# A change to a kernel

A Trainium2 kernel in raw Bass. Each change is traced through the code before it is run; then its result is given, and at the end why.

## The inputs

The reference program's inputs, by name, type and shape:

~~~text
x: float32 [128, 32, 256]
ctx_1024: float32 [128, 257, 256]
L0_xattn_Wq: float32 [256, 256]
L0_xattn_bq: float32 [256]
L0_xattn_Wk: float32 [256, 256]
L0_xattn_bk: float32 [256]
L0_xattn_Wv: float32 [256, 256]
L0_xattn_bv: float32 [256]
L0_attn_Wq: float32 [128, 256]
L0_attn_bq: float32 [128]
L0_attn_Wk: float32 [128, 256]
L0_attn_bk: float32 [128]
L0_attn_Wv: float32 [128, 256]
L0_attn_bv: float32 [128]
L0_attn_Wo: float32 [256, 128]
L0_attn_bo: float32 [256]
L0_ffn_w1: float32 [1024, 256]
L0_ffn_w2: float32 [256, 1024]
L1_xattn_wq: float32 [16, 16, 16]
L1_xattn_bq: float32 [16, 16]
L1_xattn_wk: float32 [16, 16, 16]
L1_xattn_bk: float32 [16, 16]
L1_xattn_wv: float32 [16, 16, 16]
L1_xattn_bv: float32 [16, 16]
L1_xattn_wo: float32 [256, 256]
L1_xattn_bo: float32 [256]
L1_attn_Wq: float32 [256, 256]
L1_attn_bq: float32 [256]
L1_attn_Wk: float32 [256, 256]
L1_attn_bk: float32 [256]
L1_attn_Wv: float32 [256, 256]
L1_attn_bv: float32 [256]
L1_ffn_router_w: float32 [8, 256]
L1_ffn_w1: float32 [8, 256, 1024]
L1_ffn_w2: float32 [8, 1024, 256]
~~~

## The kernel

This version passes the check below. Parts that the changes do not touch are left out, as marked.

~~~python
from contextlib import ExitStack
import numpy as np
import concourse.bass as bass
from concourse import mybir
F32 = mybir.dt.float32
BF16 = mybir.dt.bfloat16
U32 = mybir.dt.uint32
I32 = mybir.dt.int32
ALU = mybir.AluOpType
ACT = mybir.ActivationFunctionType
AX = mybir.AxisListType.X
P = 128
S = 32
NB = P // S
D = 256
H = D // P
KEYS = 257
KT = (KEYS - 1) // P
HD = 128
HEADS = 16
DH = D // HEADS
G = 4
HG = HEADS // G
GD = HG * DH
FF = 1024
FK = FF // P
EXP = 8
TOPK = 2
EPS = 1e-5
MAGIC = 1.5 * 2.0 ** 23
MASKED = -1e30
LNS = 6
CONSTS = ["ident", "causal", "band", "head_of_col", "head_of_dim", "fold", "before", "ones", "rev8", "trash", "row", "eids"]
WIDTH = {"ident": P, "causal": P, "band": P, "head_of_col": D, "head_of_dim": HG, "fold": S, "before": P,
         "ones": P, "rev8": EXP, "trash": TOPK, "row": 1, "eids": EXP}
FULL = ["x0_Wq_T", "x0_Wk_T", "x0_Wv", "x1_woT", "a1_Wq", "a1_Wk", "a1_Wv"]
ROWS = ["x0_bv", "a0_bo", "x1_bo", "a1_bv"]
COLS = ["x0_bq", "x1_bq", "x1_bv", "a1_bq", "a1_bk"]
class Signal:
    def __init__(self, handle, per):
        self.handle, self.per = handle, per
    def at(self, r, k):
        return r * self.per + k
def build(nc, t_in, out):
# ... lines 45 to 48 left out
    blocks = tokens * TOPK // P + EXP
    assert blocks % 2 == 0 and rounds % 2 == 0 and blocks <= P
    xres = nc.dram_tensor("xres", [rounds, 2, P, D], F32).ap()
    xnorm = nc.dram_tensor("xnorm", [rounds, 2, P, D], F32).ap()
    xrows = nc.dram_tensor("xrows", [blocks + TOPK, P, D], F32).ap()
    yrows = nc.dram_tensor("yrows", [blocks + TOPK, P, D], F32).ap()
    top = ExitStack()
    with top:
        def sem(name, stack=top):
            return stack.enter_context(nc.semaphore(name))
        def sig(name, per):
            return Signal(sem(name), per)
        def sb_in(stack):
            return lambda name, shape, dt=F32: stack.enter_context(nc.sbuf_tensor(name, shape, dt))
        keep = sb_in(top)
        const = {n: keep("c_" + n, [P, WIDTH[n]]) for n in CONSTS}
        ident = const["ident"]
        logits = keep("logits", [P, tiles, EXP])
        ps = top.enter_context(nc.psum_tensor("ps", [P, 8, 512], F32))
# ... lines 68 to 76 left out
def stack_phase(nc, ctx, t_in, const, logits, ps, consts_loaded, zero, xrows, yrows, xres, xnorm, rounds, sem, sig, sb):
    ident = const["ident"]
# ... lines 79 to 103 left out
    def pair(name, shape, dt=F32):
        return [sb(f"{name}{j}", shape, dt) for j in (0, 1)]
# ... lines 106 to 144 left out
    NW = len(FULL) + len(ROWS) + len(COLS) + 3 + 1 + 3 + 3 + 1 + 2
# ... lines 146 to 152 left out
    LN = 2 * LNS
# ... lines 154 to 157 left out
    SM = 2 * 3
# ... lines 159 to 165 left out
    y_ps = sig("block_out_in_psum", 6)
    am_raw, am_ok, qs_inv, qs_ok, dq_ok = sig("absmax_raw", 4), sig("absmax_ready", 4), sig("absmax_inverted", 4), sig("quant_scale_ready", 4), sig("dequant_ready", 4)
    qr_ok, qz_ok, qT_ps, qT_ok = sig("scaled_rounded", 4), sig("quantised", 4), sig("quantisedT_in_psum", 4), sig("quantisedT_ready", 4)
    up_ps, hid_ok, dn_ps = sig("up_in_psum", 2), sig("hidden_ready", 2), sig("down_in_psum", 2)
    qb_ok = sig("query_blocks_ready", 2)
    U = 2 * NB
# ... lines 172 to 175 left out
    lg_ps, lg_ok = sig("logits_in_psum", 2), sig("logits_saved", 2)
    def W(eng, s, r, k):
        eng.wait_ge(s.handle, s.at(r, k))
    def ap(t):
        return t if isinstance(t, bass.AP) else t[:]
    def bank(j, b):
        return ps[:, 4 * j + b, :]
    def halves(ap):
        return ap[:, 0:H * P].rearrange("p (h t) -> p h t", h=H)
    with nc.Block() as block:
        @block.sync
        def _(sp):
            for n in CONSTS:
                sp.dma_start(const[n][:], t_in["c_" + n]).then_inc(consts_loaded, 16)
            for n in FULL:
                sp.dma_start(full[n][:], t_in[n].rearrange("(h p) d -> p h d", p=P)).then_inc(wload, 16)
            for n in ROWS:
                sp.dma_start(rows[n][:], t_in[n].partition_broadcast(P)).then_inc(wload, 16)
            for n in COLS:
                sp.dma_start(cols[n][:], t_in[n]).then_inc(wload, 16)
            for n, buf in a0_qkv.items():
                sp.dma_start(buf[:], t_in[n].rearrange("(h p) d -> p h d", p=P)).then_inc(wload, 16)
            sp.dma_start(a0_woT[:], t_in["a0_woT"]).then_inc(wload, 16)
            for n, buf in a0_col.items():
                sp.dma_start(buf[:], t_in[n]).then_inc(wload, 16)
            for n, buf in bd.items():
                sp.dma_start(buf[:], t_in[n]).then_inc(wload, 16)
            sp.dma_start(router[:], t_in["router"].rearrange("(h p) e -> p h e", p=P)).then_inc(wload, 16)
            sp.dma_start(fw_raw[0].rearrange("p (h f) -> p h f", h=H), t_in["f1"].rearrange("(h p) f -> p h f", p=P)).then_inc(wload, 16)
            sp.dma_start(fw_raw[1].rearrange("p (k d) -> p k d", k=FK), t_in["f2"].rearrange("(k p) d -> p k d", p=P)).then_inc(wload, 16)
            def load(r, s):
                for j in (0, 1):
                    sp.dma_start(xin[s][j][:], t_in["x"][r, j]).then_inc(x_in[s][j], 16)
                for j in (0, 1):
                    sp.dma_start(cT[s][j][:], t_in["cT"][r, j]).then_inc(c_in[s][j], 16)
                    sp.dma_start(cn[s][j][:], t_in["cn"][r, j]).then_inc(c_in[s][j], 16)
                    sp.dma_start(lastq[s][j][:], t_in["lastq"][r, j]).then_inc(c_in[s][j], 16)
                    sp.dma_start(lastk[s][j][:], t_in["lastk"][r, j].partition_broadcast(P)).then_inc(c_in[s][j], 16)
            def store(r):
                for j in (0, 1):
                    W(sp, x_new, r, 2 * (LNS - 2) + j + 1)
                    sp.dma_start(xres[r, j], x[j][:]).then_inc(x_saved[j], 16)
                for j in (0, 1):
                    W(sp, xn_ok, r, 2 * (LNS - 1) + j + 1)
                    sp.dma_start(xnorm[r, j], xn[j][:]).then_inc(n_saved[j], 16)
            load(0, 0)
            load(1, 1)
            sp.wait_ge(zero_ok, 1)
            n_rows = xrows.shape[0]
            sp.dma_start(xrows.rearrange("b p d -> p b d"), zero[:].broadcast_to([P, n_rows, D])).then_inc(zeroed, 16)
            sp.dma_start(yrows[n_rows - TOPK:n_rows].rearrange("b p d -> p b d"), zero[:].broadcast_to([P, TOPK, D])).then_inc(zeroed, 16)
            with sp.Fori(0, rounds // 2 - 1) as i:
                for s in (0, 1):
                    r = i * 2 + s
                    W(sp, x_new, r, 8)
                    load(r + 2, s)
                    store(r)
            for s in (0, 1):
                store(rounds - 2 + s)
            sp.wait_ge(zeroed, 32)
            for j in (0, 1):
                sp.wait_ge(x_saved[j], 16 * rounds + 16)
                sp.wait_ge(n_saved[j], 16 * rounds + 16)
        @block.tensor
        def _(pe):
# ... lines 241 to 259 left out
            pe.wait_ge(su_q, 3)
            mm(ps[:, 7, 0:2], const["ones"][:], fw_abs[:], start=True, stop=True).then_inc(su_mm, 1)
            pe.wait_ge(su_q, 20)
            pe.wait_ge(su_cp, 7)
            def norm_T(r, u):
                for j in (0, 1):
                    W(pe, xn_ok, r, 2 * (u if u < 2 else u + 1) + j + 1)
                    for h in range(H):
                        t = nc.tensor.transpose(halves(bank(j, 0))[:, h, :], xn[j][:, h * P:(h + 1) * P], ident[:])
                    t.then_inc(xnT_ps.handle, 1)
            def probs_T(r, n, parts, ready):
                for j in (0, 1):
                    W(pe, ready, r, (2 * n if ready is pr_ok else 0) + j + 1)
                    for k in range(parts):
                        t = nc.tensor.transpose(halves(bank(j, 0))[:, k, :], prob[j][:, k * P:(k + 1) * P], ident[:])
                    t.then_inc(pT_ps.handle, 1)
            def one_round(r, s):
# ... lines 277 to 302 left out
                for j in (0, 1):
                    W(pe, attT_ok, r, j + 1)
                    for k in range(H):
                        t = mm(bank(j, 1)[:, 0:D], attT[j][:, k, :], full["x0_Wv"][:, k, :], start=k == 0, stop=k == H - 1)
                    t.then_inc(y_ps.handle, 1)
                norm_T(r, 1)
                for j in (0, 1):
# ... lines 310 to 316 left out
                for j in (0, 1):
                    W(pe, q_ok, r, 2 + j + 1)
                    W(pe, k_ok, r, j + 1)
                    mm(bank(j, 3)[:, 0:P], qT[j][:, 0, :], kT[j][:, 0, :], start=True, stop=True).then_inc(sc_ps.handle, 1)
                probs_T(r, 1, 1, pn_ok)
                for j in (0, 1):
                    W(pe, pT_ok, r, 2 + j + 1)
                    W(pe, v_ok, r, j + 1)
                    mm(bank(j, 2)[:, 0:P], val[j][:, 0:HD], probT[j][:, 0, :], start=True, stop=True).then_inc(pv_ps.handle, 1)
                for j in (0, 1):
                    W(pe, attT_ok, r, 2 + j + 1)
                    mm(bank(j, 1)[:, 0:D], attT[j][:, 0, :], a0_woT[:], start=True, stop=True).then_inc(y_ps.handle, 1)
                for j in (0, 1):
                    W(pe, qz_ok, r, j + 1)
# ... lines 331 to 334 left out
                for j in (0, 1):
                    W(pe, qT_ok, r, j + 1)
                    for n in range(FF // 512):
                        for k in range(H):
                            t = mm(bank(j, 1 + n), xqT[j][:, k, :], fw[0][:, k, n * 512:(n + 1) * 512], start=k == 0, stop=k == H - 1)
                    t.then_inc(up_ps.handle, 1)
                for j in (0, 1):
                    W(pe, qz_ok, r, 2 + j + 1)
                    dst = bank(j, 3).bitcast(BF16)
                    for k in range(FK):
                        t = nc.tensor.transpose(dst[:, k * P:(k + 1) * P], hq[j][:, k * P:(k + 1) * P], identb[:])
                    t.then_inc(qT_ps.handle, 1)
                for j in (0, 1):
                    W(pe, qT_ok, r, 2 + j + 1)
                    for k in range(FK):
                        t = mm(bank(j, 0)[:, 0:D], hqT[j][:, k, :], fw[1][:, k, :], start=k == 0, stop=k == FK - 1)
                    t.then_inc(dn_ps.handle, 1)
                norm_T(r, 2)
                for j in (0, 1):
                    W(pe, xnT_ok, r, 4 + j + 1)
                    for h in range(H):
                        t = mm(halves(bank(j, 1))[:, h, :], x1_B[:, h, :], xnT[j][:, h, :], start=True, stop=True)
                    t.then_inc(q_ps.handle, 1)
                for v in range(U + 2):
                    if v < U:
# ... lines 360 to 362 left out
                        for g in range(G):
# ... lines 364 to 366 left out
                            mm(ps[:, g, 0:KEYS], qblk[j][lo:lo + GD, g // 2, b, :, :].rearrange("p h q -> p (h q)"),
                               cT[s][j][lo:lo + GD, g // 2, b, :], start=True, stop=True).then_inc(s1_ps.handle, 1)
                    if v >= 2:
                        u = v - 2
# ... lines 371 to 374 left out
                        for h in range(H):
                            t = mm(ps[:, 7, h * S:(h + 1) * S], om[j][:, 2 * h:2 * h + 2, :].rearrange("p g d -> p (g d)"), const["fold"][:], start=True, stop=True)
                        t.then_inc(f1_ps.handle, 1)
                    if 1 <= v <= U:
                        u = v - 1
                        b, j = u // 2, u % 2
                        for g in range(G):
# ... lines 382 to 384 left out
                            for k in range(KT):
                                t = nc.tensor.transpose(ps[:, 4 + g // 2, ((g % 2) * KT + k) * P:((g % 2) * KT + k + 1) * P], p1[j][:, g, k * P:(k + 1) * P], ident[:])
                            t.then_inc(t1_ps.handle, 1)
                        if u >= 1:
# ... lines 389 to 395 left out
                for j in (0, 1):
                    W(pe, f1_ok, r, U)
                    for k in range(H):
                        t = mm(bank(j, 1)[:, 0:D], attT[j][:, k, :], x1_W[:, k, :], start=k == 0, stop=k == H - 1)
                    t.then_inc(y_ps.handle, 1)
                norm_T(r, 3)
                for j in (0, 1):
# ... lines 403 to 417 left out
                for j in (0, 1):
                    W(pe, pT_ok, r, 4 + j + 1)
                    W(pe, v_ok, r, 2 + j + 1)
                    mm(bank(j, 1)[:, 0:D], probT[j][:, 0, :], val[j][:], start=True, stop=True).then_inc(pv_ps.handle, 1)
                norm_T(r, 4)
                for j in (0, 1):
# ... lines 424 to 426 left out
                    t.then_inc(lg_ps.handle, 1)
            with pe.Fori(0, rounds // 2) as i:
                for s in (0, 1):
                    one_round(i * 2 + s, s)
        @block.scalar
        def _(act):
            A = nc.scalar.activation
            act.wait_ge(consts_loaded, 16 * len(CONSTS))
            act.wait_ge(wload, 16 * NW)
            def norm_T(r, u):
                for j in (0, 1):
                    W(act, xnT_ps, r, 2 * u + j + 1)
                    A(xnT[j][:], halves(bank(j, 0)), ACT.Copy).then_inc(xnT_ok.handle, 1)
            def softmax(r, n, width):
                for j in (0, 1):
                    W(act, nm_ok, r, 2 * n + j + 1)
                    src = bank(j, 2)[:, 0:width] if n == 0 else att[j][:, 0:width]
                    A(prob[j][:, 0:width], src, ACT.Exp, bias=nmax[j][:], accum_out=rsum[j][:]).then_inc(pr_ok.handle, 1)
            def probs_T(r, n, parts):
                for j in (0, 1):
                    W(act, pT_ps, r, 2 * n + j + 1)
                    A(probT[j][:, 0:parts, :], halves(bank(j, 0))[:, 0:parts, :], ACT.Copy).then_inc(pT_ok.handle, 1)
            def one_round(r, s):
                norm_T(r, 0)
                for j in (0, 1):
                    W(act, q_ps, r, j + 1)
                    for h in range(H):
                        t = A(qT[j][:, h, :], halves(bank(j, 1))[:, h, :], ACT.Identity, bias=x0_c[:, h:h + 1])
# ... lines 455 to 457 left out
                for j in (0, 1):
                    W(act, attT_ps, r, j + 1)
                    A(attT[j][:], halves(bank(j, 0)), ACT.Copy).then_inc(attT_ok.handle, 1)
                norm_T(r, 1)
                for j in (0, 1):
                    W(act, q_ps, r, 2 + j + 1)
                    A(qT[j][:, 0, :], halves(bank(j, 1))[:, 0, :], ACT.Identity, bias=a0_col["a0_bq"][:]).then_inc(q_ok.handle, 1)
                    A(kT[j][:, 0, :], halves(bank(j, 1))[:, 1, :], ACT.Identity, bias=a0_col["a0_bk"][:]).then_inc(k_ok.handle, 1)
                softmax(r, 1, P)
                probs_T(r, 1, 1)
                for j in (0, 1):
                    W(act, pv_ps, r, 2 + j + 1)
                    A(attT[j][:, 0, :], bank(j, 2)[:, 0:P], ACT.Identity, bias=a0_col["a0_bv"][:]).then_inc(attT_ok.handle, 1)
                for j in (0, 1):
                    W(act, qT_ps, r, j + 1)
                    A(xqT[j][:].rearrange("p h t -> p (h t)"), bank(j, 0).bitcast(BF16)[:, 0:H * P], ACT.Copy).then_inc(qT_ok.handle, 1)
                for j in (0, 1):
                    W(act, up_ps, r, j + 1)
                    W(act, dq_ok, r, j + 1)
                    A(hid[j], ps[:, 4 * j + 1:4 * j + 3, :].rearrange("p b f -> p (b f)"), ACT.Gelu, scale=dq[j][:, 0:1]).then_inc(hid_ok.handle, 1)
                for j in (0, 1):
                    W(act, qT_ps, r, 2 + j + 1)
                    A(hqT[j][:].rearrange("p k t -> p (k t)"), bank(j, 3).bitcast(BF16), ACT.Copy).then_inc(qT_ok.handle, 1)
                norm_T(r, 2)
                for v in range(U + 1):
                    if v < U:
                        j = v % 2
                        for g in range(G):
                            W(act, m1_ok, r, G * v + g + 1)
                            A(p1[j][:, g, :], ps[:, g, 0:KEYS], ACT.Exp, bias=nmax1[j][:, g:g + 1], accum_out=rsum1[j][:, g:g + 1]).then_inc(e1_ok.handle, 1)
                    if v >= 1:
                        u = v - 1
                        W(act, t1_ps, r, G * u + 2)
                        A(p1T[u % 2][:, 0:2].rearrange("p g k t -> p (g k t)"), ps[:, 4, :], ACT.Copy).then_inc(t1_act.handle, 1)
                norm_T(r, 3)
                for j in (0, 1):
                    W(act, q_ps, r, 6 + j + 1)
                    for h in range(H):
                        t = A(qT[j][:, h, :], halves(bank(j, 1))[:, h, :], ACT.Identity, bias=cols["a1_bq"][:, h:h + 1])
# ... lines 497 to 502 left out
                norm_T(r, 4)
            act.wait_ge(su_cp, 7)
            with act.Fori(0, rounds // 2) as i:
                for s in (0, 1):
                    one_round(i * 2 + s, s)
        @block.gpsimd
        def _(pool):
            nc.gpsimd.memset(zero[:], 0.0).then_inc(zero_ok, 1)
            nc.gpsimd.memset(minus_half[:], -0.5).then_inc(half_set, 1)
            pool.wait_ge(half_set, 1)
            pool.wait_ge(wload, 16 * NW)
            def rstds(r, u):
                for j in (0, 1):
                    W(pool, ln_ve, r, 2 * u + j + 1)
                    nc.gpsimd.tensor_tensor(rstd[j][:], ve[j][:], minus_half[:], ALU.pow).then_inc(ln_rs.handle, 1)
            def plus_bias(r, n, name):
                for j in (0, 1):
                    W(pool, x_new, r, 2 * n + j + 1)
                    nc.gpsimd.tensor_tensor(xb[j][:], x[j][:], rows[name][:], ALU.add).then_inc(xb_ok.handle, 1)
            def one_round(r, s):
                for j in (0, 1):
                    pool.wait_ge(x_in[s][j], (r - s) * 8 + 16)
                    nc.gpsimd.tensor_tensor(xb[j][:], xin[s][j][:], rows["x0_bv"][:], ALU.add).then_inc(xb_ok.handle, 1)
                rstds(r, 0)
                plus_bias(r, 0, "a0_bo")
                rstds(r, 1)
                rstds(r, 2)
                plus_bias(r, 2, "x1_bo")
                rstds(r, 3)
                plus_bias(r, 3, "a1_bv")
                rstds(r, 4)
                rstds(r, 5)
            pool.wait_ge(su_cp, 7)
            with pool.Fori(0, rounds // 2) as i:
                for s in (0, 1):
                    one_round(i * 2 + s, s)
        @block.vector
        def _(dve):
# ... lines 541 to 545 left out
            t.then_inc(su_cp, 1)
            v_.tensor_copy(identb[:], ident[:]).then_inc(su_q, 1)
            for n in (0, 1):
                v_.tensor_reduce(fw_abs[:, n:n + 1], fw_raw[n], AX, ALU.add, apply_absolute_value=True).then_inc(su_q, 1)
            dve.wait_ge(su_mm, 2)
            v_.tensor_scalar(fw_scale[:], ps[:, 7, 0:2], 1.0 / (D * FF), EPS, ALU.mult, ALU.max).then_inc(su_q, 1)
# ... lines 552 to 595 left out
            def row_max(r, n, width, scale, mask):
                for j in (0, 1):
                    W(dve, sc_ps, r, 2 * n + j + 1)
                    if mask is None:
                        v_.tensor_reduce(nmax[j][:], bank(j, 2)[:, 0:width], AX, ALU.max, negate=True).then_inc(nm_ok.handle, 1)
                    else:
                        src = bank(j, 3 if n == 1 else 0)[:, 0:width]
                        v_.scalar_tensor_tensor(att[j][:, 0:width], src, scale, mask[:], ALU.mult, ALU.add).then_inc(sc_m.handle, 1)
                if mask is not None:
                    for j in (0, 1):
                        W(dve, sc_m, r, 2 * (n - 1) + j + 1)
                        v_.tensor_reduce(nmax[j][:], att[j][:, 0:width], AX, ALU.max, negate=True).then_inc(nm_ok.handle, 1)
            def inverse_sum(r, n):
                for j in (0, 1):
                    W(dve, pr_ok, r, 2 * n + j + 1)
                    v_.reciprocal(rinv[j][:], rsum[j][:]).then_inc(ri_ok.handle, 1)
            def quantise(r, n, src, rounded, q, width):
                for j in (0, 1):
                    if n == 0:
                        W(dve, xn_ok, r, 4 + j + 1)
                    else:
                        W(dve, hid_ok, r, j + 1)
                    v_.tensor_reduce(am[j][:], ap(src[j]), AX, ALU.max, apply_absolute_value=True).then_inc(am_raw.handle, 1)
                for j in (0, 1):
                    W(dve, am_raw, r, 2 * n + j + 1)
# ... lines 621 to 634 left out
            def one_round(r, s):
# ... lines 636 to 645 left out
                for j in (0, 1):
                    W(dve, y_ps, r, j + 1)
                    W(dve, xb_ok, r, j + 1)
                    v_.tensor_tensor(x[j][:], bank(j, 1)[:, 0:D], xb[j][:], ALU.add).then_inc(x_new.handle, 1)
# ... lines 650 to 658 left out
                for j in (0, 1):
                    W(dve, y_ps, r, 2 + j + 1)
                    W(dve, xb_ok, r, 2 + j + 1)
                    v_.tensor_tensor(x[j][:], bank(j, 1)[:, 0:D], xb[j][:], ALU.add).then_inc(x_new.handle, 1)
# ... lines 663 to 677 left out
                for v in range(U + 2):
                    if v < U:
                        j = v % 2
                        for g in range(G):
                            W(dve, s1_ps, r, G * v + g + 1)
                            v_.tensor_reduce(nmax1[j][:, g:g + 1], ps[:, g, 0:KEYS], AX, ALU.max, negate=True).then_inc(m1_ok.handle, 1)
                    if v >= 2:
                        u = v - 2
# ... lines 686 to 705 left out
                for j in (0, 1):
                    W(dve, y_ps, r, 4 + j + 1)
                    W(dve, xb_ok, r, 4 + j + 1)
                    v_.tensor_tensor(x[j][:], bank(j, 1)[:, 0:D], xb[j][:], ALU.add).then_inc(x_new.handle, 1)
# ... lines 710 to 721 left out
                for j in (0, 1):
                    W(dve, lg_ps, r, j + 1)
                    v_.tensor_copy(logits[:, r * 2 + j, :], bank(j, 2)[:, 0:EXP]).then_inc(lg_ok.handle, 1)
            with dve.Fori(0, rounds // 2) as i:
                for s in (0, 1):
                    one_round(i * 2 + s, s)
def expert_phase(nc, t_in, const, logits, ps, xres, xnorm, xrows, yrows, out, rounds, cap, blocks, zero, sem, sig, sb):
    ident = const["ident"]
    T = rounds * 2
    w1 = sb("w1", [P, EXP, H, FF])
    w2 = sb("w2", [P, EXP, FK, D])
    hold = sb("rt_hold", [P, 2])
    prob = sb("rt_prob", [P, T, EXP])
# ... lines 735 to 738 left out
    tmp = sb("rt_tmp", [P, T])
    scan = [sb(f"rt_scan{n}", [P, T, TOPK * EXP]) for n in (0, 1)]
    pos = sb("rt_pos", [P, T, TOPK, EXP])
    kept = sb("rt_kept", [P, T, TOPK])
    gate = sb("gate", [P, T, TOPK])
    slotf = sb("rt_slotf", [P, T, TOPK])
    slot = sb("slot", [P, T, TOPK], U32)
    count = sb("rt_count", [P, EXP])
    first = sb("rt_first", [P, EXP])
    nb_i = sb("rt_blocks_i", [P, EXP], I32)
    nb = sb("rt_blocks", [P, EXP])
    upto = sb("rt_upto", [P, EXP + 1])
    ge = sb("rt_ge", [P, EXP])
    lt = sb("rt_lt", [P, EXP])
    tab = sb("rt_tab", [P, 1])
    tab_i = sb("block_expert", [1, P], I32)
    xs = [sb(f"xs{b}", [P, D]) for b in (0, 1)]
    ix = [sb(f"ix{b}", [P, TOPK], U32) for b in (0, 1)]
    xe = [sb(f"xe{b}", [P, D]) for b in (0, 1)]
    xeT = [sb(f"xeT{b}", [P, H, P]) for b in (0, 1)]
    he = [sb(f"he{b}", [P, FF]) for b in (0, 1)]
    heT = [sb(f"heT{b}", [P, FK, P]) for b in (0, 1)]
    ye = [sb(f"ye{b}", [P, D]) for b in (0, 1)]
    xo = [sb(f"xo{b}", [P, D]) for b in (0, 1)]
    yg = [[sb(f"yg{b}{k}", [P, D]) for k in range(TOPK)] for b in (0, 1)]
    w_in = sem("expert_weights_in")
    rt = sem("routing_step")
    rt_exp = sem("routing_exp")
    rt_pe = sem("routing_sums_in_psum")
    tab_ok = sem("block_table_ready")
    xs_in = [sem(f"norm_rows_in{b}") for b in (0, 1)]
    ix_ok = sig("slots_staged", 2)
    sent = [sem(f"rows_sent{b}") for b in (0, 1)]
    carried = sem("waits_carried")
    xe_in = [sem(f"block_in{b}") for b in (0, 1)]
    ye_out = [sem(f"block_out{b}") for b in (0, 1)]
    xeT_ps, xeT_ok, up_ps, he_ok = sig("block_xT_in_psum", 2), sig("block_xT_ready", 2), sig("block_up_in_psum", 4), sig("block_hidden", 4)
    heT_ps, heT_lo, heT_hi, y_ps, ye_ok = sig("block_hiddenT_in_psum", 4), sig("block_hiddenT_lo", 2), sig("block_hiddenT_hi", 2), sig("block_y_in_psum", 2), sig("block_y", 2)
    xo_in = [sem(f"residual_in{b}") for b in (0, 1)]
    yg_in = [sem(f"expert_rows_in{b}") for b in (0, 1)]
    ix2_ok, g_ok, xo_ok = sig("slots_staged_again", 2), sig("gated_first", 2), sig("output_ready", 2)
    out_saved = [sem(f"output_saved{b}") for b in (0, 1)]
    def W(eng, s, r, k):
        eng.wait_ge(s.handle, s.at(r, k))
    R_LOGIT, R_HOT, R_KEPT, R_TAB = {}, {}, {}, {}
    def routing(dve):
        v_ = nc.vector
        n = [0]
        def step(ins):
            n[0] += 1
            ins.then_inc(rt, 1)
            dve.wait_ge(rt, n[0])
            return n[0]
        def bc(ap, axis, size):
            shape = list(ap.shape)
            shape.insert(axis, size)
            return ap.unsqueeze(axis).broadcast_to(shape)
        step(v_.tensor_reduce(tmp[:], logits[:], AX, ALU.max))
        R_LOGIT[0] = step(v_.tensor_tensor(prob[:], logits[:], bc(tmp[:], 2, EXP), ALU.subtract))
        dve.wait_ge(rt_exp, 1)
        step(v_.tensor_reduce(tmp[:], prob[:], AX, ALU.add))
        step(v_.reciprocal(tmp[:], tmp[:]))
        step(v_.tensor_tensor(prob[:], prob[:], bc(tmp[:], 2, EXP), ALU.mult))
        src = prob
        for k in range(TOPK):
            step(v_.tensor_reduce(best[:, k, :], src[:], AX, ALU.max))
            step(v_.tensor_tensor(key[:], src[:], bc(best[:, k, :], 2, EXP), ALU.is_equal))
            step(v_.tensor_tensor(key[:], key[:], bc(const["rev8"][:], 1, T), ALU.mult))
            step(v_.tensor_reduce(tmp[:], key[:], AX, ALU.max))
            R_HOT[0] = step(v_.tensor_tensor(hot[:, :, k, :], key[:], bc(tmp[:], 2, EXP), ALU.is_equal))
            if k == 0:
                step(v_.scalar_tensor_tensor(prob2[:], hot[:, :, 0, :], -2.0, prob[:], ALU.mult, ALU.add))
                src = prob2
        step(v_.tensor_tensor(tmp[:], best[:, 0, :], best[:, 1, :], ALU.add))
        step(v_.reciprocal(tmp[:], tmp[:]))
        for k in range(TOPK):
            step(v_.tensor_tensor(gate[:, :, k], best[:, k, :], tmp[:], ALU.mult))
        def running(width, inside, totals):
            a, b = scan
            step(v_.tensor_copy(a[:, :, 0:width], totals))
            d = 1
# ... lines 820 to 826 left out
            step(v_.tensor_tensor(b[:, :, 0:width], b[:, :, 0:width], inside, ALU.add))
            return a, b
        TE = TOPK * EXP
        dve.wait_ge(rt_pe, 1)
# ... lines 831 to 837 left out
        total, where = running(EXP, ps[:, 2, 0:T * EXP].rearrange("p (t e) -> p t e", e=EXP), ps[:, 3, 0:T * EXP].rearrange("p (t e) -> p t e", e=EXP))
        step(v_.tensor_copy(count[:], total[:, T - 1, 0:EXP]))
        step(v_.tensor_scalar(count[:], count[:], float(P - 1), None, ALU.add))
        step(v_.tensor_copy(nb_i[:], count[:]))
        step(v_.tensor_scalar(nb_i[:], nb_i[:], P.bit_length() - 1, None, ALU.arith_shift_right))
        step(v_.tensor_copy(nb[:], nb_i[:]))
        step(v_.memset(upto[:], 0.0))
        for e in range(EXP):
            step(v_.tensor_tensor(upto[:, e + 1:e + 2], upto[:, e:e + 1], nb[:, e:e + 1], ALU.add))
        step(v_.tensor_scalar(first[:], upto[:, 0:EXP], float(P), None, ALU.mult))
        step(v_.tensor_tensor(where[:, :, 0:EXP], where[:, :, 0:EXP], bc(first[:], 1, T), ALU.add))
        for k in range(TOPK):
            step(v_.tensor_tensor(pos[:, :, k, :], hot[:, :, k, :], where[:, :, 0:EXP], ALU.mult))
        step(v_.tensor_reduce(slotf[:], pos[:], AX, ALU.add))
        step(v_.tensor_scalar(kept[:], kept[:], -1.0, 1.0, ALU.mult, ALU.add))
        step(v_.tensor_tensor(kept[:], kept[:], bc(const["trash"][:], 1, T), ALU.mult))
        step(v_.tensor_tensor(slotf[:], slotf[:], kept[:], ALU.add))
        step(v_.tensor_copy(slot[:], slotf[:]))
        for b in (0, 1):
            v_.tensor_copy(ix[b][:], slot[:, b, :]).then_inc(ix_ok.handle, 1)
        step(v_.tensor_scalar(ge[:], upto[:, 0:EXP], const["row"][:], None, ALU.is_le))
        step(v_.tensor_scalar(lt[:], upto[:, 1:EXP + 1], const["row"][:], None, ALU.is_gt))
        step(v_.tensor_tensor(ge[:], ge[:], lt[:], ALU.mult))
        step(v_.tensor_tensor(lt[:], ge[:], const["eids"][:], ALU.mult))
        R_TAB[0] = step(v_.tensor_reduce(tab[:], lt[:], AX, ALU.add))
        dve.wait_ge(rt_pe, 3)
        v_.tensor_copy(tab_i[:], ps[0:1, 4, 0:P]).then_inc(tab_ok, 1)
    with nc.Block() as block:
        @block.vector
        def _(dve):
            v_ = nc.vector
            routing(dve)
            with dve.Fori(1, rounds) as i:
                for b in (0, 1):
                    dve.wait_ge(sent[b], i * 32)
                    v_.tensor_copy(ix[b][:], slot[:, i * 2 + b, :]).then_inc(ix_ok.handle, 1)
            with dve.Fori(0, blocks // 2) as i:
                for b in (0, 1):
                    W(dve, heT_ps, i, 2 * b + 2)
                    v_.tensor_copy(heT[b][:, FK // 2:FK, :].rearrange("p k t -> p (k t)"), ps[:, 4 * b + 1, :]).then_inc(heT_hi.handle, 1)
                    W(dve, y_ps, i, b + 1)
                    dve.wait_ge(ye_out[b], i * 16 + 16)
                    v_.tensor_copy(ye[b][:], ps[:, 4 * b, D:2 * D]).then_inc(ye_ok.handle, 1)
            def stage_slots(i, b):
                v_.tensor_copy(ix[b][:], slot[:, i * 2 + b, :]).then_inc(ix2_ok.handle, 1)
            def combine(i):
                for b in (0, 1):
                    dve.wait_ge(yg_in[b], i * 32 + 32)
                    dve.wait_ge(xo_in[b], i * 16 + 16)
                    v_.scalar_tensor_tensor(xo[b][:], yg[b][0][:], gate[:, i * 2 + b, 0:1], xo[b][:], ALU.mult, ALU.add).then_inc(g_ok.handle, 1)
                for b in (0, 1):
                    W(dve, g_ok, i, b + 1)
                    v_.scalar_tensor_tensor(xo[b][:], yg[b][1][:], gate[:, i * 2 + b, 1:2], xo[b][:], ALU.mult, ALU.add).then_inc(xo_ok.handle, 1)
            for b in (0, 1):
                stage_slots(0, b)
            with dve.Fori(0, rounds - 1) as i:
                combine(i)
                for b in (0, 1):
                    stage_slots(i + 1, b)
            combine(rounds - 1)
        @block.tensor
        def _(pe):
            mm = nc.tensor.matmul
            TE = TOPK * EXP
            for src, s, width, at in ((hot[:].rearrange("p t k e -> p (t k e)"), R_HOT, T * TE, 0), (key[:].rearrange("p t e -> p (t e)"), R_KEPT, T * EXP, 2)):
                pe.wait_ge(rt, s[0] if s is R_KEPT else R_HOT[0])
                mm(ps[:, at, 0:width], const["before"][:], src, start=True, stop=True)
                mm(ps[:, at + 1, 0:width], const["ones"][:], src, start=True, stop=True).then_inc(rt_pe, 1)
            pe.wait_ge(rt, R_TAB[0])
            mm(ps[0:1, 4, 0:P], tab[:], ident[:], start=True, stop=True).then_inc(rt_pe, 1)
            pe.wait_ge(tab_ok, 1)
            pe.wait_ge(w_in, 2 * EXP * 16)
            with pe.Fori(0, blocks // 2) as i:
                for b in (0, 1):
                    e = pe.value_load(tab_i[0:1, bass.ds(i * 2 + b, 1)], min_val=0, max_val=EXP - 1)
                    pe.wait_ge(xe_in[b], i * 16 + 16)
                    for h in range(H):
                        t = nc.tensor.transpose(ps[:, 4 * b, h * P:(h + 1) * P], xe[b][:, h * P:(h + 1) * P], ident[:])
                    t.then_inc(xeT_ps.handle, 1)
                    W(pe, xeT_ok, i, b + 1)
                    for n in range(2):
                        for k in range(H):
                            t = mm(ps[:, 4 * b + 1 + n, :], xeT[b][:, k, :], w1[:, e, k, n * 512:(n + 1) * 512], start=k == 0, stop=k == H - 1)
                        t.then_inc(up_ps.handle, 1)
                    for n in range(2):
                        W(pe, he_ok, i, 2 * b + n + 1)
                        for k in range(FK // 2):
                            f = n * FK // 2 + k
                            t = nc.tensor.transpose(ps[:, 4 * b + (3, 1)[n], k * P:(k + 1) * P], he[b][:, f * P:(f + 1) * P], ident[:])
                        t.then_inc(heT_ps.handle, 1)
                    W(pe, heT_lo, i, b + 1)
                    W(pe, heT_hi, i, b + 1)
                    for k in range(FK):
                        t = mm(ps[:, 4 * b, D:2 * D], heT[b][:, k, :], w2[:, e, k, :], start=k == 0, stop=k == FK - 1)
                    t.then_inc(y_ps.handle, 1)
        @block.scalar
        def _(act):
            A = nc.scalar.activation
            act.wait_ge(rt, R_LOGIT[0])
            A(prob[:], prob[:], ACT.Exp).then_inc(rt_exp, 1)
            with act.Fori(0, blocks // 2) as i:
                for b in (0, 1):
                    W(act, xeT_ps, i, b + 1)
                    A(xeT[b][:].rearrange("p h t -> p (h t)"), ps[:, 4 * b, 0:D], ACT.Copy).then_inc(xeT_ok.handle, 1)
                    for n in range(2):
                        W(act, up_ps, i, 2 * b + n + 1)
                        A(he[b][:, n * 512:(n + 1) * 512], ps[:, 4 * b + 1 + n, :], ACT.Gelu).then_inc(he_ok.handle, 1)
                    W(act, heT_ps, i, 2 * b + 1)
                    A(heT[b][:, 0:FK // 2, :].rearrange("p k t -> p (k t)"), ps[:, 4 * b + 3, :], ACT.Copy).then_inc(heT_lo.handle, 1)
        @block.gpsimd
        def _(pool):
            g = nc.gpsimd
            pool.sem_inc(carried, 1)
            x_flat, y_flat = xrows.rearrange("b p d -> (b p) d"), yrows.rearrange("b p d -> (b p) d")
            with pool.Fori(0, rounds) as i:
                for b in (0, 1):
                    pool.wait_ge(xs_in[b], i * 16 + 16)
                    W(pool, ix_ok, i, b + 1)
                    pool.wait_ge(carried, i * 2 + b + 1)
                    g.tensor_tensor(hold[:, 0:1], zero[:, 0, 0:1], zero[:, 0, 0:1], ALU.add).then_inc(carried, 1)
                    for k in range(TOPK):
                        g.indirect_dma_start(x_flat, bass.IndirectOffsetOnAxis(ap=ix[b][:, k:k + 1], axis=0), xs[b][:], None).then_inc(sent[b], 16)
            with pool.Fori(0, rounds) as i:
                for b in (0, 1):
                    for q in (0, 1):
                        pool.wait_ge(ye_out[q], 16 * (blocks // 2) + 16)
                    W(pool, ix2_ok, i, b + 1)
                    pool.wait_ge(carried, rounds * 2 + i * 2 + b + 1)
                    g.tensor_tensor(hold[:, 0:1], zero[:, 0, 0:1], zero[:, 0, 0:1], ALU.add).then_inc(carried, 1)
                    for k in range(TOPK):
                        g.indirect_dma_start(yg[b][k][:], None, y_flat, bass.IndirectOffsetOnAxis(ap=ix[b][:, k:k + 1], axis=0)).then_inc(yg_in[b], 16)
        @block.sync
        def _(sp):
            for b in (0, 1):
                sp.sem_inc(ye_out[b], 16)
                sp.sem_inc(out_saved[b], 16)
            for e in range(EXP):
                sp.dma_start(w1[:, e], t_in["m_w1"][e]).then_inc(w_in, 16)
                sp.dma_start(w2[:, e], t_in["m_w2"][e]).then_inc(w_in, 16)
            for b in (0, 1):
                sp.dma_start(xs[b][:], xnorm[0, b]).then_inc(xs_in[b], 16)
            with sp.Fori(1, rounds) as i:
                for b in (0, 1):
                    sp.wait_ge(sent[b], i * 32)
                    sp.dma_start(xs[b][:], xnorm[i, b]).then_inc(xs_in[b], 16)
            for b in (0, 1):
                sp.wait_ge(sent[b], rounds * 32)
            with sp.Fori(0, blocks // 2) as i:
                for b in (0, 1):
                    sp.dma_start(xe[b][:], xrows[i * 2 + b]).then_inc(xe_in[b], 16)
                    W(sp, ye_ok, i, b + 1)
                    sp.dma_start(yrows[i * 2 + b], ye[b][:]).then_inc(ye_out[b], 16)
            with sp.Fori(0, rounds) as i:
                for b in (0, 1):
                    sp.wait_ge(out_saved[b], i * 16 + 16)
                    sp.dma_start(xo[b][:], xres[i, b]).then_inc(xo_in[b], 16)
                for b in (0, 1):
                    W(sp, xo_ok, i, b + 1)
                    sp.dma_start(out[i, b], xo[b][:]).then_inc(out_saved[b], 16)
            for b in (0, 1):
                sp.wait_ge(out_saved[b], rounds * 16 + 16)
def shape_constants(np, blocks):
    f = np.float32
    p = np.arange(P)
    same = p[:, None] // S == p[None, :] // S
    c = {}
    c["ident"] = np.eye(P, dtype=f)
    c["causal"] = np.where(same & (p[None, :] <= p[:, None]), 0.0, MASKED).astype(f)
    c["band"] = np.where(same & (abs(p[None, :] - p[:, None]) <= 2), 0.0, MASKED).astype(f)
    col = np.arange(D)
    c["head_of_col"] = (p[:, None] // S == (col[None, :] % GD) // DH).astype(f)
    c["head_of_dim"] = (((p % GD) // DH)[:, None] == np.arange(HG)[None, :]).astype(f) * f(DH ** -0.5)
    c["fold"] = (p[:, None] % S == np.arange(S)[None, :]).astype(f)
    c["before"] = (p[:, None] < p[None, :]).astype(f)
    c["ones"] = np.ones((P, P), f)
    c["rev8"] = np.broadcast_to((EXP - np.arange(EXP)).astype(f), (P, EXP))
    c["trash"] = (blocks * P + np.arange(TOPK)[None, :] * P + p[:, None]).astype(f)
    c["row"] = p[:, None].astype(f)
    c["eids"] = np.broadcast_to(np.arange(EXP).astype(f), (P, EXP))
    return {"c_" + n: np.ascontiguousarray(a) for n, a in c.items()}
def lay_out(np, v):
    a = {n: np.asarray(x) for n, x in v.items()}
    B = a["x"].shape[0]
    rounds = B // NB // 2
    tokens = B * S
    d = shape_constants(np, tokens * TOPK // P + EXP)
    d["x"] = a["x"].reshape(rounds, 2, P, D)
    ctx = a["ctx_1024"].reshape(rounds, 2, NB, KEYS, D)
# ... lines 1026 to 1035 left out
    def column(x):
        return x.reshape(H, P).T
    d["x0_bq"], d["a1_bq"], d["a1_bk"] = column(a["L0_xattn_bq"]), column(a["L1_attn_bq"]), column(a["L1_attn_bk"])
    d["x1_bq"], d["x1_bv"] = column(a["L1_xattn_bq"].reshape(-1)), column(a["L1_xattn_bv"].reshape(-1))
# ... lines 1040 to 1050 left out
    d["m_w1"] = a["L1_ffn_w1"].reshape(EXP, H, P, FF).transpose(0, 2, 1, 3)
    d["m_w2"] = a["L1_ffn_w2"].reshape(EXP, FK, P, D).transpose(0, 2, 1, 3)
    return {n: np.ascontiguousarray(x) for n, x in d.items()}
def kernel(**inputs):
    import numpy as _np
    import concourse.bacc as _bacc
    from concourse import mybir as _mybir
    from concourse.bass_utils import run_bass_kernel_spmd as _run
    arrays = lay_out(_np, inputs)
    nc = _bacc.Bacc("TRN2", target_bir_lowering=False, num_devices=1)
    handles = {n: nc.dram_tensor("in_" + n, a.shape, _mybir.dt.from_np(a.dtype), kind="ExternalInput").ap() for n, a in arrays.items()}
    shape = arrays["x"].shape
    out = nc.dram_tensor("out_0", shape, F32, kind="ExternalOutput").ap()
    build(nc, handles, out)
    r = _run(nc, [{"in_" + n: a for n, a in arrays.items()}], core_ids=[0])
    return r.results[0]["out_0"].reshape(inputs["x"].shape)
~~~

## The check

Each version is built for the chip and then run in the instruction-level simulator with its race detector on. The run must end, and the outputs must be finite and agree with the reference within bounds. A version can fail by a data race, a semaphore race, a deadlock, NaN or inf, wrong values, a read of memory that it has not written, or a refusal by the build. The simulator fills memory that was never written with NaN and refuses most reads of bytes that still belong to an earlier tile. The race detector takes semaphore waits and drains, with what follows from them, as order. Queue order serves between TensorE's matmuls and transposes, except in the row-tile case below; on another engine it does not order a compute instruction's write after an earlier compute instruction's read, whatever the distance. It also counts as data races, when nothing orders them, two engines on one PSUM bank and 32-partition quadrant, reads included; two matmuls from different row tiles of one tiling mode into one bank and quadrant; and two Pool instructions in which different Q7 cores both read or both write the same 16 partitions, the cores being counted from each operand's start partition. A wait on an engine's compute instruction covers its earlier compute instructions. Most reads of SBUF or PSUM bytes last written under another tensor's name are refused, padding included.

## Change 1, to the kernel above

~~~diff
--- before.py
+++ after.py
@@ -772,14 +772,22 @@
     carried = sem("waits_carried")
     xe_in = [sem(f"block_in{b}") for b in (0, 1)]
     ye_out = [sem(f"block_out{b}") for b in (0, 1)]
-    xeT_ps, xeT_ok, up_ps, he_ok = sig("block_xT_in_psum", 2), sig("block_xT_ready", 2), sig("block_up_in_psum", 4), sig("block_hidden", 4)
-    heT_ps, heT_lo, heT_hi, y_ps, ye_ok = sig("block_hiddenT_in_psum", 4), sig("block_hiddenT_lo", 2), sig("block_hiddenT_hi", 2), sig("block_y_in_psum", 2), sig("block_y", 2)
+    xeT_ps, xeT_ok, up_ps, he_ok = sig("block_xT_in_psum", 1), sig("block_xT_ready", 1), sig("block_up_in_psum", 2), sig("block_hidden", 2)
+    heT_ps, heT_lo, heT_hi, y_ps, ye_ok = sig("block_hiddenT_in_psum", 2), sig("block_hiddenT_lo", 1), sig("block_hiddenT_hi", 1), sig("block_y_in_psum", 1), sig("block_y", 1)
     xo_in = [sem(f"residual_in{b}") for b in (0, 1)]
     yg_in = [sem(f"expert_rows_in{b}") for b in (0, 1)]
     ix2_ok, g_ok, xo_ok = sig("slots_staged_again", 2), sig("gated_first", 2), sig("output_ready", 2)
     out_saved = [sem(f"output_saved{b}") for b in (0, 1)]
     def W(eng, s, r, k):
         eng.wait_ge(s.handle, s.at(r, k))
+    def skewed(eng, block_work):
+        for u in (0, 1):
+            block_work(u, u, first=u == 0)
+        with eng.Fori(1, blocks // 2 - 1) as i:
+            for b in (0, 1):
+                block_work(i * 2 + b, b)
+        for u in (blocks - 2, blocks - 1):
+            block_work(u, u % 2, last=u == blocks - 1)
     R_LOGIT, R_HOT, R_KEPT, R_TAB = {}, {}, {}, {}
     def routing(dve):
         v_ = nc.vector
@@ -871,13 +879,22 @@
                 for b in (0, 1):
                     dve.wait_ge(sent[b], i * 32)
                     v_.tensor_copy(ix[b][:], slot[:, i * 2 + b, :]).then_inc(ix_ok.handle, 1)
-            with dve.Fori(0, blocks // 2) as i:
-                for b in (0, 1):
-                    W(dve, heT_ps, i, 2 * b + 2)
-                    v_.tensor_copy(heT[b][:, FK // 2:FK, :].rearrange("p k t -> p (k t)"), ps[:, 4 * b + 1, :]).then_inc(heT_hi.handle, 1)
-                    W(dve, y_ps, i, b + 1)
-                    dve.wait_ge(ye_out[b], i * 16 + 16)
-                    v_.tensor_copy(ye[b][:], ps[:, 4 * b, D:2 * D]).then_inc(ye_ok.handle, 1)
+            def block_copies(u, b, first=False, last=False):
+                if not last:
+                    W(dve, xeT_ps, u + 1, 1)
+                    v_.tensor_copy(xeT[1 - b][:].rearrange("p h t -> p (h t)"), ps[:, 3 * (1 - b), 0:D]).then_inc(xeT_ok.handle, 1)
+                if not first:
+                    down_copy(u - 1, 1 - b)
+                W(dve, heT_ps, u, 2)
+                v_.tensor_copy(heT[b][:, FK // 2:FK, :].rearrange("p k t -> p (k t)"), ps[:, 3 * b + 2, :]).then_inc(heT_hi.handle, 1)
+            def down_copy(u, b):
+                W(dve, y_ps, u, 1)
+                dve.wait_ge(ye_out[b], (u - b) * 8 + 16)
+                v_.tensor_copy(ye[b][:], ps[:, 3 * b, D:2 * D]).then_inc(ye_ok.handle, 1)
+            W(dve, xeT_ps, 0, 1)
+            v_.tensor_copy(xeT[0][:].rearrange("p h t -> p (h t)"), ps[:, 0, 0:D]).then_inc(xeT_ok.handle, 1)
+            skewed(dve, block_copies)
+            down_copy(blocks - 1, 1)
             def stage_slots(i, b):
                 v_.tensor_copy(ix[b][:], slot[:, i * 2 + b, :]).then_inc(ix2_ok.handle, 1)
             def combine(i):
@@ -907,43 +924,51 @@
             mm(ps[0:1, 4, 0:P], tab[:], ident[:], start=True, stop=True).then_inc(rt_pe, 1)
             pe.wait_ge(tab_ok, 1)
             pe.wait_ge(w_in, 2 * EXP * 16)
-            with pe.Fori(0, blocks // 2) as i:
-                for b in (0, 1):
-                    e = pe.value_load(tab_i[0:1, bass.ds(i * 2 + b, 1)], min_val=0, max_val=EXP - 1)
-                    pe.wait_ge(xe_in[b], i * 16 + 16)
-                    for h in range(H):
-                        t = nc.tensor.transpose(ps[:, 4 * b, h * P:(h + 1) * P], xe[b][:, h * P:(h + 1) * P], ident[:])
-                    t.then_inc(xeT_ps.handle, 1)
-                    W(pe, xeT_ok, i, b + 1)
-                    for n in range(2):
-                        for k in range(H):
-                            t = mm(ps[:, 4 * b + 1 + n, :], xeT[b][:, k, :], w1[:, e, k, n * 512:(n + 1) * 512], start=k == 0, stop=k == H - 1)
-                        t.then_inc(up_ps.handle, 1)
-                    for n in range(2):
-                        W(pe, he_ok, i, 2 * b + n + 1)
-                        for k in range(FK // 2):
-                            f = n * FK // 2 + k
-                            t = nc.tensor.transpose(ps[:, 4 * b + (3, 1)[n], k * P:(k + 1) * P], he[b][:, f * P:(f + 1) * P], ident[:])
-                        t.then_inc(heT_ps.handle, 1)
-                    W(pe, heT_lo, i, b + 1)
-                    W(pe, heT_hi, i, b + 1)
-                    for k in range(FK):
-                        t = mm(ps[:, 4 * b, D:2 * D], heT[b][:, k, :], w2[:, e, k, :], start=k == 0, stop=k == FK - 1)
-                    t.then_inc(y_ps.handle, 1)
+            def rows_T(u, b):
+                pe.wait_ge(xe_in[b], (u - b) * 8 + 16)
+                for h in range(H):
+                    t = nc.tensor.transpose(ps[:, 3 * b, h * P:(h + 1) * P], xe[b][:, h * P:(h + 1) * P], ident[:])
+                t.then_inc(xeT_ps.handle, 1)
+            def down(u, b, e):
+                W(pe, heT_lo, u, 1)
+                W(pe, heT_hi, u, 1)
+                for k in range(FK):
+                    t = mm(ps[:, 3 * b, D:2 * D], heT[b][:, k, :], w2[:, e, k, :], start=k == 0, stop=k == FK - 1)
+                t.then_inc(y_ps.handle, 1)
+            def expert(u):
+                return pe.value_load(tab_i[0:1, bass.ds(u, 1)], min_val=0, max_val=EXP - 1)
+            def block_products(u, b, first=False, last=False):
+                e = expert(u)
+                W(pe, xeT_ok, u, 1)
+                for n in range(2):
+                    for k in range(H):
+                        t = mm(ps[:, 3 * b + 1 + n, :], xeT[b][:, k, :], w1[:, e, k, n * 512:(n + 1) * 512], start=k == 0, stop=k == H - 1)
+                    t.then_inc(up_ps.handle, 1)
+                if not last:
+                    rows_T(u + 1, 1 - b)
+                if not first:
+                    down(u - 1, 1 - b, expert(u - 1))
+                for n in range(2):
+                    W(pe, he_ok, u, n + 1)
+                    for k in range(FK // 2):
+                        f = n * FK // 2 + k
+                        t = nc.tensor.transpose(ps[:, 3 * b + 1 + n, k * P:(k + 1) * P], he[b][:, f * P:(f + 1) * P], ident[:])
+                    t.then_inc(heT_ps.handle, 1)
+            rows_T(0, 0)
+            skewed(pe, block_products)
+            down(blocks - 1, 1, expert(blocks - 1))
         @block.scalar
         def _(act):
             A = nc.scalar.activation
             act.wait_ge(rt, R_LOGIT[0])
             A(prob[:], prob[:], ACT.Exp).then_inc(rt_exp, 1)
-            with act.Fori(0, blocks // 2) as i:
-                for b in (0, 1):
-                    W(act, xeT_ps, i, b + 1)
-                    A(xeT[b][:].rearrange("p h t -> p (h t)"), ps[:, 4 * b, 0:D], ACT.Copy).then_inc(xeT_ok.handle, 1)
-                    for n in range(2):
-                        W(act, up_ps, i, 2 * b + n + 1)
-                        A(he[b][:, n * 512:(n + 1) * 512], ps[:, 4 * b + 1 + n, :], ACT.Gelu).then_inc(he_ok.handle, 1)
-                    W(act, heT_ps, i, 2 * b + 1)
-                    A(heT[b][:, 0:FK // 2, :].rearrange("p k t -> p (k t)"), ps[:, 4 * b + 3, :], ACT.Copy).then_inc(heT_lo.handle, 1)
+            def block_gelu(u, b, first=False, last=False):
+                for n in range(2):
+                    W(act, up_ps, u, n + 1)
+                    A(he[b][:, n * 512:(n + 1) * 512], ps[:, 3 * b + 1 + n, :], ACT.Gelu).then_inc(he_ok.handle, 1)
+                W(act, heT_ps, u, 1)
+                A(heT[b][:, 0:FK // 2, :].rearrange("p k t -> p (k t)"), ps[:, 3 * b + 1, :], ACT.Copy).then_inc(heT_lo.handle, 1)
+            skewed(act, block_gelu)
         @block.gpsimd
         def _(pool):
             g = nc.gpsimd
@@ -982,11 +1007,28 @@
                     sp.dma_start(xs[b][:], xnorm[i, b]).then_inc(xs_in[b], 16)
             for b in (0, 1):
                 sp.wait_ge(sent[b], rounds * 32)
-            with sp.Fori(0, blocks // 2) as i:
+            def load_block(u, b):
+                sp.dma_start(xe[b][:], xrows[u]).then_inc(xe_in[b], 16)
+            def store_block(u, b):
+                W(sp, ye_ok, u, 1)
+                sp.dma_start(yrows[u], ye[b][:]).then_inc(ye_out[b], 16)
+            def block_transfers(u, b, first=False, last=False):
+                if not first:
+                    store_block(u - 1, 1 - b)
+                if not last:
+                    W(sp, xeT_ps, u + 1, 1)
+                    load_block(u + 3, 1 - b)
+            load_block(0, 0)
+            load_block(1, 1)
+            W(sp, xeT_ps, 0, 1)
+            load_block(2, 0)
+            block_transfers(0, 0, first=True)
+            with sp.Fori(0, (blocks - 4) // 2) as i:
                 for b in (0, 1):
-                    sp.dma_start(xe[b][:], xrows[i * 2 + b]).then_inc(xe_in[b], 16)
-                    W(sp, ye_ok, i, b + 1)
-                    sp.dma_start(yrows[i * 2 + b], ye[b][:]).then_inc(ye_out[b], 16)
+                    block_transfers(i * 2 + b + 1, 1 - b)
+            for u in range(blocks - 3, blocks):
+                block_transfers(u, u % 2, last=True)
+            store_block(blocks - 1, 1)
             with sp.Fori(0, rounds) as i:
                 for b in (0, 1):
                     sp.wait_ge(out_saved[b], i * 16 + 16)
~~~

### Trace

1. The hunks in order.
- Signals: `per` is halved, so `at(u, k)` counts per block: `xeT_ps`, `xeT_ok`, `heT_lo`, `heT_hi`, `y_ps`, `ye_ok` give u+1; `up_ps`, `he_ok`, `heT_ps` give 2u+k.
- `skewed`: blocks 0 and 1 peeled, `Fori(1, blocks // 2 - 1)` over blocks 2 to blocks-3, the last two peeled.
- DVE: takes the `xeT` copy from ACT; reads banks `3*(1-b)`, `3*b+2` and `3*b` columns D:2D.
- PE: per block u the order is up(u), `rows_T(u + 1)`, `down(u - 1)`, hidden transposes(u). Parity b owns banks 3b to 3b+2. Two `value_load`s per block.
- ACT: Gelu from banks `3*b+1+n`, low copy from bank `3*b+1`.
- SP: `xe` loads run ahead behind `xeT_ps`; stores lag one block.

2. Counts. Take blocks = N, even; its value comes from the left-out part of build. `skewed` covers 0, 1, 2..N-3, N-2, N-1, each once, with b = u % 2.
`xeT_ps`: `rows_T(0, 0)` plus one per non-last block gives N, and `rows_T(u)` is increment u+1. `y_ps`: N-1 in the blocks plus the trailing `down`, in order 0..N-1. `xeT_ok`, `ye_ok` follow the same pattern on DVE. Each of these signals is incremented by one engine only.
`xe_in[b]`: block u is load number (u-b)/2+1 of its parity, so 16 times that is `(u - b) * 8 + 16`: 16 for u=1, 32 for u=2, 48 for u=5. `ye_out[b]` starts at 16 from `sp.sem_inc`; for u=2 the wait is 32, the store of block 0. The counts agree.

3. SP coverage. Loads 0, 1, 2 come first; `block_transfers(0, 0, first=True)` loads block 3 into `xe[1]`. The loop runs u = 1..N-4 with parity `1 - b`: u=1 has parity 1 and loads block 4 into `xe[0]`; u=N-4 loads N-1 into `xe[1]`. The tail stores N-4, N-3, N-2, then `store_block(blocks - 1, 1)`. All N loads and stores are issued, so the final `ye_out[q]` is `16 * (blocks // 2) + 16`, as Pool expects.

4. Are two DMAs ever in flight on one semaphore? Load u+3 waits `W(sp, xeT_ps, u + 1, 1)`, the transposes of block u+1, which themselves waited for the whole load u+1. That wait also frees `xe[1-b]`. Load 2 waits `xeT_ps` >= 1 likewise. Store u waits `ye_ok`(u), whose copy waited for store u-2. One DMA per `xe_in` or `ye_out` semaphore at a time.

5. Deadlock? SP at u needs `ye_ok`(u-1), from `down(u - 1)` in PE block u, which first needs load u+1, issued at SP step u-2 or in the prologue. DVE at u waits `xeT_ps`(u+1), `y_ps`(u-1), `heT_ps`(u,2), in the order PE produces them. `down(u - 1)` waits `heT_hi`(u-1), issued at the end of DVE block u-1, which needs only PE block u-1. `down_copy(u - 1)` waits store u-3, issued at SP step u-2. No cycle forms.

6. Banks 3b+1 and 3b+2. The transpose for n=0 writes bank 3b+1 after `he_ok`(u,1), the Gelu that read that bank; n=1 writes 3b+2 after `he_ok`(u,2). ACT reads 3b+1 after `heT_ps`(u,1) while PE writes 3b+2; DVE reads 3b+2 after `heT_ps`(u,2). Up(u+2) rewrites both in PE block u+2, after `down(u)` in block u+1 waited `heT_lo` and `heT_hi` of u. These banks are ordered.

7. SBUF buffers. `xeT[1-b]` is rewritten for u+1 after `xeT_ps`(u+1), which covers up(u-1). `he[b]` is rewritten after `up_ps`(u), later on PE than the transposes of u-2. `heT[b]` is rewritten after `heT_ps`(u), later on PE than `down(u - 2)`. `ye[b]` is closed by the `ye_out` wait. Each is written before its first read.

8. Bank 3b is now shared within one PE block. In block u, with c = 1-b, PE issues `rows_T(u + 1, 1 - b)` into `ps[:, 3 * c, 0:256]` and increments `xeT_ps`, then `down(u - 1, 1 - b, ...)` into `ps[:, 3 * c, 256:512]`. Blocks u+1 and u-1 have the same parity, so the bank is the same. DVE does `W(dve, xeT_ps, u + 1, 1)` and at once reads `ps[:, 3 * (1 - b), 0:D]`. Is `down(u - 1)` ordered after that read?

9. Run u=1, b=1, c=0, bank 0. PE transposes block 2 into columns 0:256; `xeT_ps` reaches 3. DVE in `block_copies(1, 1)` passes its wait for 3 and starts the copy, which will raise `xeT_ok` to 3. PE goes on to `down(0, 0)`, waiting `heT_lo` >= 1 and `heT_hi` >= 1. `heT_hi` = 1 is the last instruction of DVE block 0, earlier than the copy, so it does not cover it. `heT_lo` = 1 comes from ACT block 0, which depends only on PE block 0. The last `xeT_ok` wait on PE was `W(pe, xeT_ok, 1, 1)`, value 2; value 3 is awaited only at the start of block 2, after `down(0)`. In the other direction, the copy waits for `xeT_ps`, which precedes `down(0)`; the `y_ps` wait comes after the copy. Eight matmuls write bank 0 on all 128 partitions while DVE reads bank 0 on all 128 partitions, with no order either way.

10. Do disjoint columns save it? The Trainium skill, "PSUM — Partial Sum Buffer", states that two engines on one bank and quadrant collide even at different addresses, and that guarding goes by bank and quadrant. The check counts the same case as a data race. In the passing code the down product waited, through PE's own `W(pe, xeT_ok, i, b + 1)`, for the copy out of that bank; the skew puts a different block's copy there. The pair recurs for every u from 1 to N-2: u=2 on bank 3, u=3 on bank 0. Block 0 has no `down`, the last block no `rows_T`.

11. The other pair on bank 3c: `rows_T(u + 1)` against `down_copy(u - 3)`, which read columns D:2D in DVE block u-2. PE block u waits `xeT_ok`(u), produced in DVE block u-1, later on DVE, so it is covered. Bank 4 from routing is first rewritten after `pe.wait_ge(tab_ok, 1)`, which covers all earlier DVE reads of banks 0 to 4.

12. Build and operands. The DVE copy has one fp32 PSUM input and an SBUF output; shapes are [128, 256]. Each matmul output stays within one bank. No buffer grows. `value_load` is now called more often and with constant indices; the Trainium skill does not say what limit the builder sets on that, so it remains a small open risk.

13. Weighing. Counts, DMA semaphores, SBUF buffers and the hidden banks close. The missing order between `down(u - 1)` and the DVE `xeT` copy on bank `3 * (1 - b)` holds on every schedule and first appears in block 1, on bank 0. A build refusal over the extra `value_load`s would come earlier but has no printed line behind it. The forecast is a data race, a PSUM bank conflict between TensorE and VectorE.

Verdict before the run: it fails with a data race (chance of passing: 5 in 100).

### Result

The version failed with a data race.

~~~text
PsumBankConflict: PSUM bank conflict (core 0): DVE READ(ps) and the earlier PE WRITE(ps) both use PSUM bank 0, partitions 0-31, and nothing orders them: the earlier instruction is PE instruction #5684 and engine DVE is only synchronized with PE instructions through #5676.
Prior Instruction I-4409 :  PE Matmult out=[dt.float32@ps_set+256:[[4096, 128], [1, 256]]] in=[dt.float32@w2_set:R[PE_tmp_4407][[16384, 128], [1, 256]], dt.float32@heT0_set+896:[[1024, 128], [1, 128]]] start_tensor_calc=False stop_tensor_calc=True tile_size=(128, 128) tile_position=(0, 0)  update:S[block_y_in_psum]++1
Current Instruction I-4081 : DVE TensorCopy wait:S[block_xT_in_psum]>=3 out=[dt.float32@xeT0_set:[[256, 128], [1, 256]]] in=[dt.float32@ps_set:[[4096, 128], [1, 256]]]  update:S[block_xT_ready]++1
~~~

## Trying a fix

Steps 8 to 10 found this fault. PE #5684, I-4409, is the last `down(0)` matmul into bank 0, element 256 on; DVE's I-4081 reads elements 0 to 255 after `block_xT_in_psum` >= 3, ordered only through #5676. A repair must make PE await block u+1's copy before `down(u - 1)`.

~~~diff
--- before.py
+++ after.py
@@ -947,4 +947,5 @@
                 if not last:
                     rows_T(u + 1, 1 - b)
+                    W(pe, xeT_ok, u + 1, 1)
                 if not first:
                     down(u - 1, 1 - b, expert(u - 1))
~~~

The new wait puts `down(u - 1)` behind the `xeT` copy on its bank, for every u from 1 to N-2. The copy needs only `rows_T(u + 1)`, issued just before the wait, and earlier DVE work, so no cycle forms; block 0 waits harmlessly for value 2. The last block must not wait, since `xeT_ok` ends at N, and the `if not last` branch excludes it. Other bank and buffer reuses appear closed; a hidden second fault is the remaining risk. Chance of passing: 91 in 100.

The patched version passed the check.

The run confirms the added order under the check; the patched version was not run on a chip. It cures the fault and keeps the skew, giving up the overlap of `down(u - 1)` with the next rows' copy on their shared bank. In block 0, where no `down` follows, the wait orders more than the fault needs. "A repair must make PE await" is too strong: separate banks for the transposes of the rows and the down product would also serve.

## Why change 1 failed

The deciding rule is in the message and in the Trainium skill, "PSUM — Partial Sum Buffer": two engines on one bank and quadrant need an order, even on disjoint columns. The original kernel shared bank `4 * b` likewise, protected by `W(pe, xeT_ok, i, b + 1)` before the down product. By that page a chip is harmed when the accesses overlap: status 1004, with mostly wrong reads into `xeT` (not run).

The trace in hindsight. The forecast before the first run was right, and steps 8 to 10 decided it. Step 1's "Two `value_load`s per block" is false for block 0, which has one because `first` skips `down`; a further one follows the last block. Step 5's "needs only PE block u-1" is too narrow: for u >= 4, `down_copy(u - 2)` in that DVE block also waits on `ye_out` for the store of block u-4, issued at SP step u-3, which forms no cycle either. The doubt of steps 12 and 13 is settled: the build accepted the extra `value_load`s. Steps 2 and 3 rested on `blocks`, whose value depends on left-out lines of `build`; its evenness is asserted in a printed line. The patched version passed, so no second fault that the check finds was hidden behind the first.

To carry over. When a loop is skewed so that stages of different blocks interleave, list per PSUM bank every engine access in the new order. Check that any two accesses by different engines to one bank and quadrant are ordered, whether reads or writes, even on disjoint columns.
